# A change to a kernel

A Trainium2 kernel in raw Bass. Each change is traced through the code before it is run; then its result is given, and at the end why.

## The inputs

From the reference program:

~~~python
kernel_name = 'mk_seq_postln_d1_jaxref_r4_c37fb6'
~~~

The reference program's inputs, by name, type and shape:

~~~text
L0_attn_x: float32 [4, 2048, 256]
L0_attn_w_in: float32 [768, 256]
L0_attn_b_in: float32 [768]
L0_attn_w_out: float32 [256, 256]
L0_attn_b_out: float32 [256]
L0_attn_w1: float32 [1024, 256]
L0_attn_b1: float32 [1024]
L0_attn_w2: float32 [256, 1024]
L0_attn_b2: float32 [256]
L0_attn_ln1_g: float32 [256]
L0_attn_ln1_b: float32 [256]
L0_attn_ln2_g: float32 [256]
L0_attn_ln2_b: float32 [256]
L0_ffn_gate_W: float32 [8, 256]
L0_ffn_gate_b: float32 [8]
L0_ffn_wi_W: float32 [1024, 256]
L0_ffn_wi_b: float32 [1024]
L0_ffn_wo_W: float32 [256, 1024]
L0_ffn_wo_b: float32 [256]
L0_ffn_lora_A: float32 [8, 4, 256]
L0_ffn_lora_B: float32 [8, 1024, 4]
~~~

## The kernel

This version passes the check below. Parts that the changes do not touch are left out, as marked.

~~~python
from contextlib import ExitStack
import concourse.bass as bass
from concourse import mybir
F32 = mybir.dt.float32
F32R = mybir.dt.float32r
ALU = mybir.AluOpType
ACT = mybir.ActivationFunctionType
AX = mybir.AxisListType
P = 128
B, T, D = 4, 2048, 256
H, HD = 16, 16
STRIDE = 8
F = 1024
E, R = 8, 4
EPS = 1e-5
NT = T // P
KT = D // P
FT = F // P
NQ = NT // STRIDE
QW = NQ * P
AT = 2
NA = NT // AT
AW = AT * P
XB = 4
CT = 4
NC = NT // CT
CW = CT * P
PAIRS = H // 2
PR = 2 * HD
VW = HD + 1
HROWS = 3 * HD
SROWS = HROWS + 2
HALF = P // 2
UNITS = 2 * NQ
PIECES = T // 512
MPP = NQ * PIECES
KK = NT // 2
STEPS_B = PAIRS * KK
SLOTS = 3
EARLY = 2 * MPP
LEAD = MPP + MPP // 2
ER = E * R
UROWS = 3 * ER + 2
GW = 2 * (E + ER)
LAG = 2
RING = 3
ROWS = 3
PICKA, PICKB = 6, 6
NPICK = PICKA + PICKB
CHUNKS = [2, 3, 4, 5, 6, 7, 0, 1]
PLACE = {c: q for q, c in enumerate(CHUNKS)}
BLOCKS, PHASE = [], []
for _b in range(B):
    _beside = ([("F", _b - 1, 3)] if _b else []) + [("M", _b, 1)] + ([("M", _b - 1, 0)] if _b else []) + [("M", _b, 2), ("M", _b, 3)]
    BLOCKS += _beside
    PHASE += [("projection", _b)] * len(_beside)
    _beside = [("F", _b, 1)] + ([("F", _b - 1, 0)] if _b else []) + [("F", _b, 2)]
    BLOCKS += _beside
    PHASE += [("attention", _b)] * len(_beside)
BLOCKS += [("F", B - 1, 3), ("M", B - 1, 0), ("F", B - 1, 0)]
PHASE += [("tail", B - 1)] * 3
BLOCK_OF = {s: k for k, s in enumerate(BLOCKS)}
ITEMS = FT * len(BLOCKS)
ROW_OF = [k % ROWS for k in range(len(BLOCKS) - 1)] + [(len(BLOCKS) - 2) % ROWS]
def blocks_of(what, b):
    return [k for k, s in enumerate(PHASE) if s == (what, b)]
def build_steps():
    steps = []
    put = steps.append
    pending = []
    def down(half):
        if len(pending) <= LAG:
            return
        i = pending[0]
        put(("dn", i, half))
        if half == 1:
            pending.pop(0)
            if i % FT == FT - 1:
                put(("sum", i // FT))
    def drain():
        while pending:
            i = pending.pop(0)
            put(("dn", i, 0))
            put(("dn", i, 1))
            if i % FT == FT - 1:
                put(("sum", i // FT))
    def piece(b, q, part):
        c = CHUNKS[q]
        if part == 0:
            put(("pk", b, c))
            if q and CHUNKS[q - 1]:
                put(("stx", b, CHUNKS[q - 1]))
            elif q:
                put(("stq", b))
        elif part == 1:
            put(("pv", b, c, 0))
            put(("stk", b, c))
            if c:
                put(("xc", b, c))
            if q + 1 < NA:
                put(("pb", b, CHUNKS[q + 1]))
        else:
            if q + 1 < NA:
                put(("pt", b, CHUNKS[q + 1]))
            put(("pv", b, c, 1))
            put(("vx", b, c))
            if c == 0:
                put(("pq", b))
            if q + 2 < NA:
                put(("pa", b, CHUNKS[q + 2]))
            if q and q + XB - 1 < NA:
                put(("ldx", b, CHUNKS[q + XB - 1]))
    def pieces(b):
        return [(b, q, part) for q in range(NA) for part in range(3)]
    def out_chain(b):
        return [[("ot", b, PAIRS - 1)], [("ott", b)], [("opj", b)], [("stg", b)]]
    def after(k, f):
        if k < 0:
            return
        if f == 2:
            put(("la", k))
        elif f == 4:
            put(("lb", k))
        elif f == 5:
            put(("st", k))
    def rows_in(k, f, at):
        if f == 0 and BLOCKS[k][0] == "M":
            put(("ld", k))
        if f == at and k + 2 < len(BLOCKS) - 1 and BLOCKS[k + 2][0] == "F":
            put(("ld", k + 2))
    mine = [0]
    def mx(b):
        m = mine[0]
        if m < PAIRS * MPP:
            put(("mx", b, m // MPP, m % MPP))
            mine[0] += 1
            if m % MPP == MPP - 1:
                put(("ng", b, m // MPP))
    def projection(b):
        blocks = blocks_of("projection", b)
        todo = pieces(b)
        extra = {}
        first = 0
        if b == 0:
            k = blocks[0]
            for j in range(17):
                piece(*todo.pop(0))
                for s in {8: [("l2l", k)], 11: [("l2a", k)], 13: [("l2b", k)], 14: [("tn", k, 0)], 15: [("tn", k, 1)]}.get(j, []):
                    put(s)
            share = [2] * 4
        else:
            k = blocks[1]
            for j, s in enumerate(out_chain(b - 1)):
                extra.setdefault(j, []).extend(s)
            for j, s in {3: [("l2l", k)], 5: [("l2a", k)], 6: [("l2b", k)]}.items():
                extra.setdefault(j, []).extend(s)
            share = [2] * 7 + [4] + [2] * 4
        n = FT * len(blocks)
        ended = None
        for j in range(n):
            i = FT * blocks[0] + j
            k, f = i // FT, i % FT
            ready = k + 1 if k + 1 < len(BLOCKS) else None
            now = [todo.pop(0) for _ in range(min(share[j] if j < len(share) else 0, len(todo)))]
            put(("up", i, 0))
            put(("up", i, 1))
            pending.append(i)
            if now:
                piece(*now.pop(0))
            down(0)
            down(1)
            put(("ev", i))
            if b and j == 7:
                put(("tn", k + 1, 0))
            if now:
                piece(*now.pop(0))
            if b and j == 7:
                put(("tn", k + 1, 1))
            while now:
                piece(*now.pop(0))
            after(k - 1, f)
            rows_in(k, f, 7)
            for s in extra.get(j, []):
                put(s)
            if ended is None and not todo:
                ended = j
            if ended is not None:
                if j == ended + 1:
                    put(("stx", b, CHUNKS[-1]))
                if j in (ended + 2, ended + 4, ended + 6):
                    put(("kld", b, (j - ended) // 2 - 1))
                d = j - ended - 5
                if d >= 0 and (mine[0] < EARLY) and (d % 3 != 2 or n - j <= EARLY - mine[0]):
                    mx(b)
                if j == n - 4:
                    put(("mt", b, 0))
                    put(("mtd", b, 0))
            if not (b and j < FT):
                if BLOCKS[ready][0] == "M":
                    for s in {0: [("l2l", ready)], 3: [("l2a", ready)], 5: [("l2b", ready)], 6: [("tn", ready, 0)],
                              7: [("tn", ready, 1)]}.get(f, []):
                        put(s)
                else:
                    for s in {3: [("tn", ready, 0)], 4: [("tn", ready, 1), ("xw", ready)], 5: [("ga", ready)],
                              6: [("pick", ready, 0), ("pick", ready, 1)], 7: [("pi", ready)]}.get(f, []):
                        put(s)
        assert mine[0] == EARLY, mine
    def attention(b):
        blocks = blocks_of("attention", b)
        n = FT * len(blocks)
        def scores(s):
            put(("sc", b, s // KK, s % KK))
        def maxima(s):
            if mine[0] < s + LEAD + 1:
                mx(b)
        def weighted(s):
            if s >= 0:
                put(("at", b, s // KK, s % KK))
                if s % KK == KK - 1:
                    put(("or", b, s // KK))
        alone = []
        def turns(s):
            p, kk = s // KK, s % KK
            if p and kk == 2:
                alone.append([("ot", b, p - 1)])
            if kk == 4 and p + 1 < PAIRS:
                alone.append([("mt", b, p + 1), ("mtd", b, p + 1)])
        def turned_out():
            if alone:
                for one in alone.pop(0):
                    put(one)
        def moves(s):
            p, kk = s // KK, s % KK
            if kk == 1 and p and p + 2 < PAIRS:
                put(("kld", b, p + 2))
            if s == 4:
                put(("ldg", b))
            if b + 1 < B:
                if s == 6 * KK + 1:
                    for q in range(XB):
                        put(("ldx", b + 1, CHUNKS[q]))
                for at, one in ((53, ("pa", b + 1, CHUNKS[0])), (55, ("pb", b + 1, CHUNKS[0])), (58, ("pt", b + 1, CHUNKS[0])),
                                (60, ("pa", b + 1, CHUNKS[1]))):
                    if s == at:
                        put(one)
        def step(s):
            scores(s)
            maxima(s)
            weighted(s - 1)
            turns(s)
            moves(s)
        s = 0
        for quarter in range(4 * n):
            while s < STEPS_B and s * 4 * n <= quarter * STEPS_B:
                step(s)
                s += 1
            i, part = FT * blocks[0] + quarter // 4, quarter % 4
            k, f = i // FT, i % FT
            ready = k + 1
            if part == 0:
                put(("up", i, 0))
            elif part == 1:
                put(("up", i, 1))
                pending.append(i)
                after(k - 1, f)
                rows_in(k, f, 6)
                if f == 5:
                    put(("pick", ready, 0))
            elif part == 2:
                down(0)
                hook = {0: [("tn", ready, 0)], 3: [("tn", ready, 1), ("xw", ready)], 4: [("ga", ready)], 7: [("pi", ready)]}.get(f, [])
                for one in hook:
                    put(one)
                if not hook:
                    turned_out()
            else:
                put(("ev", i))
                down(1)
                turned_out()
                if f == 5:
                    put(("pick", ready, 1))
        assert s == STEPS_B and not alone
        weighted(STEPS_B - 1)
    def tail(b):
        first, middle, last = blocks_of("tail", b)
        def items(k, extra, ended):
            for f in range(FT):
                i = FT * k + f
                put(("up", i, 0))
                put(("up", i, 1))
                pending.append(i)
                down(0)
                down(1)
                put(("ev", i))
                after(ended, f)
                for s in extra.get(f, []):
                    put(s)
        chain = out_chain(b)
        items(first, {0: chain[0], 1: chain[1], 2: chain[2], 3: chain[3], 4: [("l2l", middle)], 5: [("ld", middle)], 7: [("l2a", middle)]}, first - 1)
        put(("l2b", middle))
        put(("tn", middle, 0))
        put(("tn", middle, 1))
        items(middle, {}, first)
        drain()
        put(("la", middle))
        put(("lb", middle))
        put(("tn", last, 0))
        put(("tn", last, 1))
        put(("xw", last))
        put(("ga", last))
        put(("pick", last, 0))
        put(("pick", last, 1))
        put(("pi", last))
        items(last, {}, -1)
        drain()
        put(("la", last))
        put(("lb", last))
        put(("st", last))
    for q in range(XB):
        put(("ldx", 0, CHUNKS[q]))
    put(("pa", 0, CHUNKS[0]))
    put(("pb", 0, CHUNKS[0]))
    put(("pt", 0, CHUNKS[0]))
    put(("pa", 0, CHUNKS[1]))
    put(("setup",))
    for b in range(B):
        mine[0] = 0
        projection(b)
        attention(b)
    tail(B - 1)
    return steps
STEPS = build_steps()
COUNT = {}
_kinds = {}
for _s in STEPS:
    _kinds[_s[0]] = _kinds.get(_s[0], 0) + 1
    assert _s not in COUNT, _s
    COUNT[_s] = _kinds[_s[0]]
def N(*step):
    return COUNT[step]
def before(*step):
    kind = [s for s in STEPS if s[0] == step[0]]
    return kind[COUNT[step] - 2]
LN, LN_STEPS = {}, []
for _s in STEPS:
    if _s[0] in ("l2a", "la"):
        LN[_s] = len(LN)
        LN_STEPS.append(_s)
NORMED, FINAL = {}, {}
for _s in STEPS:
    if _s[0] == "l2b" or (_s[0] == "lb" and BLOCKS[_s[1]][0] == "M"):
        NORMED[_s] = CT * (len(NORMED) + 1)
    elif _s[0] == "lb":
        FINAL[_s] = CT * (len(FINAL) + 1)
IN, MX, OUT, UP, DOWN, KQ = 3, 2, 4, 5, 6, 2
ALONE = ("tn", "ga", "pi", "mt", "ot", "ott", "opj")
BANK, EARLIER = {}, {}
_latest = {}
_beside = False
for _s in STEPS:
    _w = _s[0]
    if _w == "sc":
        _beside = True
    elif _w == "up" and _s[2] == 0 and PHASE[_s[1] // FT][0] != "attention":
        _beside = False
    _banks = []
    if _w in ALONE:
        _banks = [UP if _beside else OUT]
    elif _w == "pt":
        _banks = [IN]
# ... lines 371 to 376 left out
    elif _w == "sc":
        _banks = [0, 1]
    elif _w == "at" and _s[3] == 0:
        _banks = [OUT]
    elif _w == "up" and _s[2] == 0:
# ... lines 382 to 384 left out
    if _banks:
        BANK[_s] = _banks[0]
        EARLIER[_s] = []
        for _n in _banks:
            if _n in _latest and _latest[_n] not in EARLIER[_s]:
                EARLIER[_s].append(_latest[_n])
            _latest[_n] = _s
X1_STORE, XS_STORE, XLOAD = {}, {}, {}
# ... lines 393 to 405 left out
ROW_STORE, ROW_LOAD, ROW_FREE = {}, {}, {}
_n, _m = [0] * ROWS, [0] * ROWS
for _s in STEPS:
    if _s[0] == "st":
        _k = ROW_OF[_s[1]]
        _n[_k] += 1
        ROW_STORE[_s[1]] = (_k, 16 * _n[_k])
    if _s[0] == "ld":
        _k = ROW_OF[_s[1]]
        _m[_k] += 1
        ROW_LOAD[_s[1]] = (_k, 16 * _m[_k])
        ROW_FREE[_s[1]] = (_k, 16 * _n[_k])
KCP, KCP_AT = [0] * SLOTS, {}
# ... lines 419 to 423 left out
KCP = [_n // B for _n in KCP]
CVB = 9
BIASES = CVB + 1 + 9
D_SETUP = BIASES + 23 + 5 + 1
A_SETUP = 25
def setup_groups():
    g = [("wout", 0)]
    g += [("qk", k) for k in range(KT)] + [("vo", k) for k in range(KT)] + [("crow", 0)]
    for w in ("M", "F"):
        g += [("up" + w, i) for i in range(4)] + [("dn" + w, i) for i in range(4)]
    g += [("ga", 0), ("bst", 0), ("bst", 1)]
    return g
SG = setup_groups()
def attention_ffn_kernel(nc, x, w_in, b_in, w_out, b_out, w1, b1, w2, b2, ln1_g, ln1_b, ln2_g, ln2_b,
                         gate_W, gate_b, wi_W, wi_b, wo_W, wo_b, lora_A, lora_B, out):
    ctx = ExitStack()
    with ctx:
        top = [nc.sbuf_base]
        def place(name, shape, dt, at=None):
            size = 4
            for n in shape[1:]:
                size *= n
            size = -(-size // 32) * 32
            if at is None:
                at = -(-top[0] // 32) * 32
                top[0] = at + size
            return nc.alloc_sbuf_tensor_at(name, shape, dt, offset=at), at + size
        def keep(name, shape, dt=F32):
            return place(name, shape, dt)[0]
        def sem(name):
            return ctx.enter_context(nc.semaphore(name))
# ... lines 455 to 458 left out
        wdn = {"M": [keep(f"w2{s}", [P, FT, D], F32R) for s in "hl"],
               "F": [keep(f"wf{s}", [P, FT, D], F32R) for s in "hl"]}
        ga = keep("ga", [P, KT, GW], F32R)
        bst = keep("bst", [UROWS, F], F32R)
        ident = keep("ident", [P, P])
# ... lines 464 to 487 left out
        hid = [[keep(f"hid{i}{s}", [P, CW], F32R) for s in "hl"] for i in range(RING)]
        rows = [keep(f"rows{i}", [P, CT, D]) for i in range(ROWS)]
        ust = keep("ust", [UROWS, CW], F32R)
        us = keep("us", [P, CT, UROWS])
# ... lines 492 to 501 left out
        SLOT = 9216
# ... lines 503 to 514 left out
        qstage = [place(f"qstage{m}", [P, 2, QW], F32R, r1 + 2048 + 2048 * m)[0] for m in range(KT)]
        xn = [place(f"xn{i}", [P, D], F32, at)[0] for i, at in enumerate((r0 + 2 * SLOT + 8192, r1 + 7168))]
        x1o = [place(f"x1o{i}", [P, AT, D], F32, r1 + 8192 + 2048 * i)[0] for i in range(2)]
        end = r1 + 12288
        assert end <= nc.sbuf_usable_end, (end, nc.sbuf_usable_end)
        at = [at0]
        def stage(name, shape, dt=F32):
            t, at[0] = place(name, shape, dt, at[0])
            assert at[0] <= r0, (name, at[0], r0)
            return t
        nwin = stage("nwin", [P, 6, D])
# ... lines 526 to 539 left out
        ps = ctx.enter_context(nc.psum_tensor("ps", [P, 8, 512], F32))
        x1_d = nc.dram_tensor("x1_d", [B, P, NQ, STRIDE, D], F32, kind="Internal").ap()
        xs_d = nc.dram_tensor("xs_d", [B, P, NQ, STRIDE, D], F32, kind="Internal").ap()
        y_d = nc.dram_tensor("y_d", [B, P, NQ, STRIDE, D], F32, kind="Internal").ap()
        k_d = nc.dram_tensor("k_d", [H, HROWS, T], F32, kind="Internal").ap()
        q_d = nc.dram_tensor("q_d", [H, HROWS, QW], F32, kind="Internal").ap()
        ones_d = nc.dram_tensor("ones_d", [2, T], F32, kind="Internal").ap()
# ... lines 547 to 559 left out
        x1ld = sem("x1ld")
        rld = [sem(f"rld{i}") for i in range(ROWS)]
        rst = [sem(f"rst{i}") for i in range(ROWS)]
        astat_done, aaggr_done = sem("astat_done"), sem("aaggr_done")
        avare_done, arstd_done, anorm_done = sem("avare_done"), sem("arstd_done"), sem("anorm_done")
        stat_done, aggr_done = sem("stat_done"), sem("aggr_done")
        vare_done, rstd_done, norm_done, final_done = sem("vare_done"), sem("rstd_done"), sem("norm_done"), sem("final_done")
        xc_done, xb_done, xs_done = sem("xc_done"), sem("xb_done"), sem("xs_done")
        ta_done, tah_done, tal_done = sem("ta_done"), sem("tah_done"), sem("tal_done")
# ... lines 569 to 588 left out
        def rows_bc(v):
            return v.rearrange("(a d) -> a d", a=1).to_broadcast([P, v.shape[0]])
        def tiles_of(t):
            return t.rearrange("p (t j) d -> p t j d", t=2)
        def flat(t):
            return t.rearrange("p t d -> p (t d)")
        block = ctx.enter_context(nc.Block())
        @block.sync
        def _(sp):
# ... lines 598 to 618 left out
            def step(what, *a):
# ... lines 620 to 624 left out
                elif what == "ldx":
                    c = a[1]
                    q = PLACE[c]
                    if q >= XB:
                        k, n = XS_STORE[(b, CHUNKS[q - XB])]
                        sp.wait_ge(xsst[k], n)
                    elif b:
                        sp.wait_ge(score_done, N("sc", b - 1, 5, KK - 1))
                    k, n = XLOAD[(b, c)]
                    sp.dma_start(xin[k][:], x_v[b, :, :, c, :]).then_inc(xld[k], 16)
# ... lines 635 to 662 left out
                elif what == "kld":
                    p = a[1]
                    i = p % SLOTS
                    if p == 0:
                        n = N("pk", b, CHUNKS[-1])
                        for j in range(2):
                            sp.wait_ge(stw[j], 48 * KT * (n // 2))
                        sp.wait_ge(stq, 48 * KT * N("pq", b))
                        sp.wait_ge(vmm_done, N("vx", b, CHUNKS[-1]))
                        if b == 0:
                            sp.wait_ge(onesw, 16)
                    elif p == 2:
                        for j in range(XB):
                            sp.wait_ge(xsst[j], max(n for (bb, _), (k, n) in XS_STORE.items() if k == j and bb == b))
                    elif p >= SLOTS:
                        sp.wait_ge(score_done, N("sc", b, p - SLOTS, KK - 1))
                    for e in range(2):
                        head = 2 * p + e
# ... lines 681 to 684 left out
                        if p < SLOTS:
                            sp.dma_start(kslot[i][HALF * e + HROWS:HALF * e + SROWS, :].bitcast(F32), ones_d).then_inc(kcp[i], 16)
                elif what == "mtd":
                    p = a[1]
                    n = N("mt", b, p)
# ... lines 690 to 702 left out
                elif what == "l2l":
# ... lines 704 to 711 left out
                    if m > 1:
                        sp.wait_ge(turn_done, N("tn", before("l2l", a[0])[1], 1))
                    if PHASE[a[0]][1] and n == 1 or PHASE[a[0]][0] == "tail":
                        last = PHASE[a[0]][1] - (PHASE[a[0]][0] != "tail")
                        sp.wait_ge(av_done, N("at", last, PAIRS - 1, KK - 1))
                    sp.dma_start(tiles_of(x1in[:]), x1_d[bb, :, :, 2 * n:2 * n + 2, :]).then_inc(x1ld, 16)
                elif what == "ld":
# ... lines 719 to 734 left out
                elif what == "st":
                    w, bb, n = BLOCKS[a[0]]
                    if w == "M":
                        sp.wait_ge(norm_done, NORMED[("lb", a[0])])
                    else:
                        sp.wait_ge(final_done, FINAL[("lb", a[0])])
                    k, _ = ROW_STORE[a[0]]
                    dst = y_d if w == "M" else o_v
# ... lines 743 to 748 left out
        def _(pool):
# ... lines 750 to 758 left out
            def step(what, *a):
# ... lines 760 to 767 left out
                elif what == "xc":
# ... lines 769 to 777 left out
                    nc.gpsimd.tensor_tensor(x1o[(n - 1) % 2][:], x_c[:], crow[:, None, :].to_broadcast([P, AT, D]), ALU.add
                                            ).then_inc(xc_done, 1)
                    pool.wait_ge(anorm_done, AT * N("pb", b, c))
                    pool.wait_ge(xc_done, n)
                    nc.gpsimd.tensor_tensor(x_c[:], x_c[:], brow[:, None, :].to_broadcast([P, AT, D]), ALU.add).then_inc(xb_done, 1)
# ... lines 783 to 817 left out
                elif what == "xw":
                    pool.wait_ge(turn_done, N("tn", a[0], 1))
                    y = rows[ROW_OF[a[0]]]
                    nc.gpsimd.tensor_tensor(y[:], y[:], wob[:, None, :].to_broadcast([P, CT, D]), ALU.add).then_inc(xw_done, 1)
# ... lines 822 to 828 left out
        def _(act):
# ... lines 830 to 860 left out
            def step(what, *a):
# ... lines 862 to 864 left out
                elif what == "pt":
# ... lines 866 to 869 left out
                    elif b and PLACE[a[1]] == 0:
                        act.wait_ge(score_done, N("sc", b - 1, 6, KK - 1))
                    nc.scalar.activation(xt[(n - 1) % 2][0][:].rearrange("p k n -> p (k n)"), ps[:, IN, :],
                                         ACT.Copy).then_inc(tah_done, 1)
                elif what == "pk":
# ... lines 875 to 879 left out
                    if b and PLACE[a[1]] == 0:
                        act.wait_ge(score_done, N("sc", b - 1, PAIRS - 1, KK - 1))
                    for m in range(KT):
                        nc.scalar.activation(kst[i][:, m, :], ps[:, KQ, AW * m:AW * (m + 1)],
                                             ACT.Identity, bias=cols[:, BIN + KT + m:BIN + KT + m + 1]).then_inc(kh_done, 1)
                elif what == "vx":
                    c = a[1]
                    act.wait_ge(vmm_done, N("vx", b, c))
                    if b and PLACE[c] == 0:
                        act.wait_ge(av_done, N("at", b - 1, PAIRS - 1, KK - 1))
                    elif PLACE[c] == 0:
                        act.wait_ge(onesw, 16)
# ... lines 892 to 909 left out
                elif what == "sc":
                    n = N("sc", *a)
                    act.wait_ge(score_done, n)
                    if a[1:] == (0, 0):
                        act.wait_ge(turn_done, N("tn", BLOCK_OF[("M", b, 3)], 1))
                    elif a[1:] == (0, 1):
                        if b:
# ... lines 917 to 921 left out
                elif what == "tn":
                    k, part = a
                    act.wait_ge(turn_done, N("tn", k, part))
                    if k >= 2 and part == 0:
                        act.wait_ge(up_done, FT * (k - 1))
                    nc.scalar.activation(turned[k % 2][0][:, part, :], ps[:, BANK[(what, *a)], :], ACT.Copy).then_inc(turnh_done, 1)
                elif what == "ott":
                    act.wait_ge(ott_done, N("ott", b))
                    if b:
                        act.wait_ge(oproj_done, b)
                    act.wait_ge(av_done, N("at", b, PAIRS - 1, KK - 1))
                    nc.scalar.activation(ot[0][:].rearrange("p k q -> p (k q)"), ps[:, BANK[(what, *a)], :], ACT.Copy).then_inc(oth_done, 1)
                elif what == "ga":
# ... lines 935 to 940 left out
                elif what == "pi":
                    n = N("pi", a[0])
                    act.wait_ge(pickt_done, n)
                    if n > 1:
                        act.wait_ge(up_done, FT * (before("pi", a[0])[1] + 1))
                    nc.scalar.activation(ust[:], ps[0:UROWS, BANK[(what, *a)], :], ACT.Copy).then_inc(ust_done, 1)
                elif what == "up" and a[1] == 1:
# ... lines 948 to 965 left out
        def _(dve):
            def setup():
                chain = [0]
                def link(ins, hold=True):
                    chain[0] += 1
                    ins.then_inc(d_setup, 1)
                    if hold:
                        dve.wait_ge(d_setup, chain[0])
# ... lines 974 to 1008 left out
                        link(nc.vector.scalar_tensor_tensor(out=wup["M"][1][:, kt, o:o + 512], in0=bank,
                                                            scalar=cols[:, G2 + kt:G2 + kt + 1], in1=wup["M"][0][:, kt, o:o + 512],
                                                            op0=ALU.mult, op1=ALU.subtract), False)
                    elif what == "upF":
                        kt, o = i // 2, 512 * (i % 2)
                        link(nc.vector.tensor_tensor(wup["F"][1][:, kt, o:o + 512], bank, wup["F"][0][:, kt, o:o + 512],
                                                     ALU.subtract), False)
# ... lines 1016 to 1032 left out
                assert chain[0] == D_SETUP, chain[0]
                dve.wait_ge(pe_setup, len(SG))
                dve.wait_ge(a_setup, A_SETUP)
            def ln_a(k, y):
# ... lines 1037 to 1040 left out
                if k >= 2:
                    what, blk = LN_STEPS[k - 2]
                    if what == "la" and BLOCKS[blk][0] == "F":
                        dve.wait_ge(final_done, FINAL[("lb", blk)])
                    else:
                        dve.wait_ge(norm_done, NORMED[("l2b" if what == "l2a" else "lb", blk)])
                for i in range(CT):
                    nc.vector.bn_aggr(mv[:, j, i, :], stats[:, j, i, :]).then_inc(aggr_done, 1)
# ... lines 1049 to 1052 left out
            def ln_b(k, y):
                j = k % 2
                dve.wait_ge(rstd_done, k + 1)
                for i in range(CT):
                    nc.vector.tensor_scalar(y[:, i, :], y[:, i, :], mv[:, j, i, 0:1], rstd[:, j, i:i + 1],
                                            ALU.subtract, ALU.mult).then_inc(norm_done, 1)
            def pick(k, part):
                g = N("ga", k)
                if part == 0:
                    dve.wait_ge(gatec_done, g)
                steps = [NPICK * (g - 1) + PICKA * part]
                def then(ins, steps=steps):
                    ins.then_inc(pick_done, 1)
                    steps[0] = steps[0] + 1
                    dve.wait_ge(pick_done, steps[0])
# ... lines 1068 to 1087 left out
            def step(what, *a):
                b = a[0] if a else None
                if what == "setup":
                    setup()
                elif what == "pa":
                    c = a[1]
                    n = N("pa", b, c)
                    i = (n - 1) % 2
                    k, v = XLOAD[(b, c)]
# ... lines 1097 to 1103 left out
                    nc.vector.tensor_scalar(avare[:, i, :], amv[:, i, :, 1], EPS, None, ALU.add).then_inc(avare_done, 1)
                elif what == "pb":
                    c = a[1]
                    n = N("pb", b, c)
                    i = (n - 1) % 2
                    dve.wait_ge(arstd_done, n)
# ... lines 1110 to 1150 left out
                elif what == "ng":
# ... lines 1152 to 1164 left out
                    nc.vector.tensor_tensor(negs[:, :, 1, :].bitcast(F32R), best, negs[:, :, 0, :], ALU.subtract).then_inc(negs_done, 1)
                elif what == "or":
                    p = a[1]
                    n = N("or", *a)
                    dve.wait_ge(av_done, KK * n)
                    if p:
                        dve.wait_ge(oturn_done, n - 1)
# ... lines 1172 to 1200 left out
                elif what == "l2b":
                    ln_b(LN[("l2a", *a)], x1in)
                elif what == "tn":
                    k, part = a
                    dve.wait_ge(turnh_done, N("tn", k, part))
                    nc.vector.tensor_tensor(turned[k % 2][1][:, part, :], ps[:, BANK[(what, *a)], :], turned[k % 2][0][:, part, :],
                                            ALU.subtract).then_inc(turnl_done, 1)
                elif what == "sum":
                    k = a[0]
                    y = rows[ROW_OF[k]]
                    if BLOCKS[k][0] == "M":
                        i, v = ROW_LOAD[k]
                        dve.wait_ge(rld[i], v)
                    else:
                        dve.wait_ge(xw_done, N("xw", k))
                    for h in range(2):
                        dve.wait_ge(half_done if h == 0 else down_done, FT * (k + 1))
                        part = flat(y[:, 2 * h:2 * h + 2, :])
                        nc.vector.tensor_tensor(part, part, ps[:, DOWN + h, :], ALU.add).then_inc(sum_done, 1)
                    dve.wait_ge(sum_done, 2 * (k + 1))
                elif what == "la":
                    ln_a(LN[("la", *a)], rows[ROW_OF[a[0]]])
                elif what == "lb" and BLOCKS[a[0]][0] == "M":
                    ln_b(LN[("la", *a)], rows[ROW_OF[a[0]]])
                elif what == "pick":
                    pick(*a)
            for s in STEPS:
                step(*s)
        @block.tensor
        def _(pe):
            mm = nc.tensor.matmul
            def three(o, l, r, start, stop):
                mm(o, l[0], r[0], start=start, stop=False, skip_group_check=True)
                mm(o, l[0], r[1], start=False, stop=False, skip_group_check=True)
                return mm(o, l[1], r[0], start=False, stop=stop, skip_group_check=True)
            def setup():
                n_a = n_d = 0
                freed = []
                for k, (what, i) in enumerate(SG):
                    if k == IN:
                        pe.wait_ge(tal_done, 1)
                    if k >= 8:
                        pe.wait_ge(a_setup, freed[k - 8][0])
                        pe.wait_ge(d_setup, BIASES + freed[k - 8][1])
                    n_a += {"wout": 2, "crow": 0}.get(what, 1)
                    n_d += what != "bst"
                    freed.append((n_a, n_d))
                    o = ps[:, k % 8, :]
                    def turn(col, src, rows=P, n=P):
                        return nc.tensor.transpose(o[0:n, col:col + rows], src, ident[0:rows, 0:rows])
# ... lines 1251 to 1275 left out
                    elif what in ("dnM", "dnF"):
                        pe.wait_ge(wload[5 if what == "dnM" else 7], 16)
                        w = nw2 if what == "dnM" else nwo
                        for f in range(2):
                            for m in range(2):
                                last = turn(D * f + P * m, w[:, m, P * (2 * i + f):P * (2 * i + f) + P])
                    elif what == "ga":
                        pe.wait_ge(wload[8], 32)
                        for m in range(KT):
# ... lines 1285 to 1292 left out
            def bank_free(*s):
                for what, *a in EARLIER.get(s, []):
                    if what == "pt":
                        pe.wait_ge(tal_done, N(what, *a))
# ... lines 1297 to 1306 left out
                    elif what == "sc":
                        pe.wait_ge(exp_done, N(what, *a))
                    elif what == "at":
                        pe.wait_ge(oraw_done, N("or", a[0], a[1]))
                    elif what == "up":
                        pe.wait_ge(act_done, a[0] + 1)
                    elif what == "dn":
                        pe.wait_ge(sum_done, 2 * (a[0] // FT) + a[1] + 1)
                    elif what == "tn":
                        pe.wait_ge(turnl_done, N(what, *a))
                    elif what == "mt":
                        pe.wait_ge(mt_done, N(what, *a))
                    elif what == "ot":
# ... lines 1320 to 1322 left out
                    elif what == "opj":
                        pe.wait_ge(x1g_done, N(what, *a))
                    elif what == "ga":
                        pe.wait_ge(gatec_done, N(what, *a))
                    elif what == "pi":
                        pe.wait_ge(ust_done, N(what, *a))
            def step(what, *a):
# ... lines 1330 to 1333 left out
                bank_free(what, *a)
                bank = BANK.get((what, *a))
                if what == "pt":
                    n = N("pt", b, a[1])
# ... lines 1338 to 1367 left out
                elif what == "mx":
# ... lines 1369 to 1376 left out
                    last.then_inc(maxmm_done, 1)
                elif what == "mt":
                    pe.wait_ge(negs_done, 2 * N("ng", *a))
                    nc.tensor.transpose(ps[0:2 * UNITS, bank, 0:P], negs[:].rearrange("p e h t -> p (e h t)"), ident[:]
                                        ).then_inc(mturn_done, 1)
                elif what == "sc":
                    p, kk = a[1:]
                    if kk == 0:
                        pe.wait_ge(mcp, 32 * N("mt", b, p))
                    for i in range(2):
                        at = P * (2 * kk + i)
                        for e in range(2):
                            half = slice(HALF * e, HALF * e + SROWS)
                            last = mm(ps[:, e, QW * i:QW * i + QW], kslot[p % SLOTS][half, at:at + P], qslot[p % SLOTS][half, :],
                                      start=True, stop=True)
                    last.then_inc(score_done, 1)
                elif what == "at":
                    p, kk = a[1:]
                    n = N("at", *a)
                    pe.wait_ge(exp_done, n)
                    for i in range(2):
                        for e in range(2):
                            v = ((2 * kk + i) * H + 2 * p + e) * VW
                            at = PR * (2 * i + e)
                            last = mm(ps[at:at + PR, OUT, 0:QW], vals[:, v:v + PR], prob[(n - 1) % 2][:, e, i, :],
                                      start=kk == 0, stop=kk == KK - 1)
                    last.then_inc(av_done, 1)
                elif what == "ot":
                    pe.wait_ge(oraw_done, N("or", *a))
                    for t in range(NQ):
                        last = mm(ps[:, bank, 2 * PR * t:2 * PR * (t + 1)], oraw[:, P * t:P * t + P], fold[:], start=t == 0, stop=True,
                                  skip_group_check=True)
                    last.then_inc(oturn_done, 1)
                elif what == "ott":
                    pe.wait_ge(otok_done, NQ * N("ot", b, PAIRS - 1))
                    for k in range(KT):
                        for t in range(NQ):
                            last = nc.tensor.transpose(ps[:, bank, QW * k + P * t:QW * k + P * t + P], otok[:, t, P * k:P * k + P], ident[:])
                    last.then_inc(ott_done, 1)
                elif what == "opj":
                    pe.wait_ge(oth_done, N("ott", b))
                    pe.wait_ge(otl_done, N("ott", b))
                    for t in range(NQ):
                        for k in range(KT):
                            last = three(ps[:, bank, D * t:D * t + D], [o[:, k, P * t:P * t + P] for o in ot],
                                         [w[:, k, :] for w in wo], t == 0 and k == 0, k == KT - 1)
                    last.then_inc(oproj_done, 1)
                elif what == "tn":
                    k, part = a
                    if BLOCKS[k][0] == "M":
                        y = x1in
                        pe.wait_ge(norm_done, NORMED[("l2b", k)])
                    elif k in ROW_LOAD:
                        i, v = ROW_LOAD[k]
                        y = rows[i]
                        pe.wait_ge(rld[i], v)
                    else:
                        y = rows[ROW_OF[k]]
                        pe.wait_ge(norm_done, NORMED[("lb", k - 1)])
                    for i in range(CT):
                        last = nc.tensor.transpose(ps[:, bank, P * i:P * i + P], y[:, i, P * part:P * part + P], ident[:])
                    last.then_inc(turn_done, 1)
                elif what == "ga":
                    k = a[0]
                    pe.wait_ge(turnl_done, N("tn", k, 1))
                    t = turned[k % 2]
                    for i in range(CT):
                        for m in range(KT):
                            for h in range(2):
                                last = mm(ps[:, bank, GW * i:GW * i + GW], t[h][:, m, P * i:P * i + P], ga[:, m, :],
                                          start=i == 0 and m == 0 and h == 0, stop=m == KT - 1 and h == 1, skip_group_check=True)
                    last.then_inc(gate_done, 1)
                elif what == "pi":
                    pe.wait_ge(pick_done, NPICK * N("ga", *a))
                    for i in range(CT):
                        last = nc.tensor.transpose(ps[0:UROWS, bank, P * i:P * i + P], us[:, i, :], ident[:])
                    last.then_inc(pickt_done, 1)
                elif what == "up":
                    i, k = a
                    blk, f = i // FT, i % FT
                    w = BLOCKS[blk][0]
                    if f == 0:
                        pe.wait_ge(turnl_done, N("tn", blk, k))
                    last = three(ps[:, UP, :], [t[:, k, P * f:P * f + P] for t in wup[w]], [t[:, k, :] for t in turned[blk % 2]],
                                 k == 0, w == "M" and k == KT - 1)
                    if w == "F" and k == KT - 1:
                        if f == 0:
                            pe.wait_ge(ust_done, N("pi", blk))
                        last = mm(ps[:, UP, :], bst[:, P * f:P * f + P], ust[:], start=False, stop=True, skip_group_check=True)
                    if k == KT - 1:
                        last.then_inc(up_done, 1)
                elif what == "dn":
                    i, h = a
                    blk, f = i // FT, i % FT
                    pe.wait_ge(lo_done, i + 1)
                    for j in range(2):
                        at = P * (2 * h + j)
                        last = three(ps[:, DOWN + h, D * j:D * j + D], [t[:, at:at + P] for t in hid[i % RING]],
                                     [t[:, f, :] for t in wdn[BLOCKS[blk][0]]], f == 0 and j == 0, f == FT - 1)
                    last.then_inc(half_done if h == 0 else down_done, 1)
            for s in STEPS:
                step(*s)
_INS = ["L0_attn_x", "L0_attn_w_in", "L0_attn_b_in", "L0_attn_w_out", "L0_attn_b_out", "L0_attn_w1", "L0_attn_b1",
        "L0_attn_w2", "L0_attn_b2", "L0_attn_ln1_g", "L0_attn_ln1_b", "L0_attn_ln2_g", "L0_attn_ln2_b",
        "L0_ffn_gate_W", "L0_ffn_gate_b", "L0_ffn_wi_W", "L0_ffn_wi_b", "L0_ffn_wo_W", "L0_ffn_wo_b",
        "L0_ffn_lora_A", "L0_ffn_lora_B"]
def kernel(**inputs):
# ... lines 1484 to 1488 left out
    for name in _INS:
        a = _np.ascontiguousarray(inputs[name])
        arrays[f"in_{name}"] = a
        args.append(nc.dram_tensor(f"in_{name}", a.shape, mybir.dt.from_np(a.dtype), kind="ExternalInput").ap())
    args.append(nc.dram_tensor("out_0", (B, T, D), F32, kind="ExternalOutput").ap())
# ... lines 1494 to 1497 left out
~~~

## The check

Each version is built for the chip and then run in the instruction-level simulator with its race detector on. The run must end, and the outputs must be finite and agree with the reference within bounds. A version can fail by a data race, a semaphore race, a deadlock, NaN or inf, wrong values, a read of memory that it has not written, or a refusal by the build. The simulator fills memory that was never written with NaN and refuses most reads of bytes that still belong to an earlier tile. The race detector takes semaphore waits and drains, with what follows from them, as order. Queue order serves between TensorE's matmuls and transposes, except in the row-tile case below; on another engine it does not order a compute instruction's write after an earlier compute instruction's read, whatever the distance. It also counts as data races, when nothing orders them, two engines on one PSUM bank and 32-partition quadrant, reads included; two matmuls from different row tiles of one tiling mode into one bank and quadrant; and two Pool instructions in which different Q7 cores both read or both write the same 16 partitions, the cores being counted from each operand's start partition. A wait on an engine's compute instruction covers its earlier compute instructions. Most reads of SBUF or PSUM bytes last written under another tensor's name are refused, padding included.

## Change 1, to the kernel above

~~~diff
--- before.py
+++ after.py
@@ -54,14 +54,14 @@
     _beside = ([("F", _b - 1, 3)] if _b else []) + [("M", _b, 1)] + ([("M", _b - 1, 0)] if _b else []) + [("M", _b, 2), ("M", _b, 3)]
     BLOCKS += _beside
     PHASE += [("projection", _b)] * len(_beside)
-    _beside = [("F", _b, 1)] + ([("F", _b - 1, 0)] if _b else []) + [("F", _b, 2)]
+    _beside = [("F", _b, 1)] + ([("F", _b - 1, 0)] if _b else []) + ([("F", _b, 2)] if _b + 1 < B else [])
     BLOCKS += _beside
     PHASE += [("attention", _b)] * len(_beside)
-BLOCKS += [("F", B - 1, 3), ("M", B - 1, 0), ("F", B - 1, 0)]
-PHASE += [("tail", B - 1)] * 3
+BLOCKS += [("F", B - 1, 3), ("M", B - 1, 0), ("F", B - 1, 2), ("F", B - 1, 0)]
+PHASE += [("tail", B - 1)] * 4
 BLOCK_OF = {s: k for k, s in enumerate(BLOCKS)}
 ITEMS = FT * len(BLOCKS)
-ROW_OF = [k % ROWS for k in range(len(BLOCKS) - 1)] + [(len(BLOCKS) - 2) % ROWS]
+ROW_OF = [k % ROWS for k in range(len(BLOCKS) - 1)] + [(len(BLOCKS) - 3) % ROWS]
 def blocks_of(what, b):
     return [k for k, s in enumerate(PHASE) if s == (what, b)]
 def build_steps():
@@ -87,6 +87,8 @@
     def piece(b, q, part):
         c = CHUNKS[q]
         if part == 0:
+            if q + 1 < NA:
+                put(("pb", b, CHUNKS[q + 1]))
             put(("pk", b, c))
             if q and CHUNKS[q - 1]:
                 put(("stx", b, CHUNKS[q - 1]))
@@ -95,10 +97,10 @@
         elif part == 1:
             put(("pv", b, c, 0))
             put(("stk", b, c))
+            if q + 2 < NA:
+                put(("pa", b, CHUNKS[q + 2]))
             if c:
                 put(("xc", b, c))
-            if q + 1 < NA:
-                put(("pb", b, CHUNKS[q + 1]))
         else:
             if q + 1 < NA:
                 put(("pt", b, CHUNKS[q + 1]))
@@ -106,8 +108,6 @@
             put(("vx", b, c))
             if c == 0:
                 put(("pq", b))
-            if q + 2 < NA:
-                put(("pa", b, CHUNKS[q + 2]))
             if q and q + XB - 1 < NA:
                 put(("ldx", b, CHUNKS[q + XB - 1]))
     def pieces(b):
@@ -126,7 +126,7 @@
     def rows_in(k, f, at):
         if f == 0 and BLOCKS[k][0] == "M":
             put(("ld", k))
-        if f == at and k + 2 < len(BLOCKS) - 1 and BLOCKS[k + 2][0] == "F":
+        if f == at and PHASE[k][0] != "tail" and k + 2 < len(BLOCKS) - 1 and BLOCKS[k + 2][0] == "F":
             put(("ld", k + 2))
     mine = [0]
     def mx(b):
@@ -221,12 +221,12 @@
         alone = []
         def turns(s):
             p, kk = s // KK, s % KK
-            if p and kk == 2:
+            if p and kk == 3:
                 alone.append([("ot", b, p - 1)])
             if kk == 4 and p + 1 < PAIRS:
-                alone.append([("mt", b, p + 1), ("mtd", b, p + 1)])
-        def turned_out():
-            if alone:
+                alone.insert(0, [("mt", b, p + 1), ("mtd", b, p + 1)])
+        def turned_out(hook):
+            if alone and (alone[0][0][0] == "mt" or not hook):
                 for one in alone.pop(0):
                     put(one)
         def moves(s):
@@ -249,7 +249,7 @@
             weighted(s - 1)
             turns(s)
             moves(s)
-        s = 0
+        s, hook = 0, []
         for quarter in range(4 * n):
             while s < STEPS_B and s * 4 * n <= quarter * STEPS_B:
                 step(s)
@@ -264,25 +264,25 @@
                 pending.append(i)
                 after(k - 1, f)
                 rows_in(k, f, 6)
-                if f == 5:
-                    put(("pick", ready, 0))
             elif part == 2:
                 down(0)
-                hook = {0: [("tn", ready, 0)], 3: [("tn", ready, 1), ("xw", ready)], 4: [("ga", ready)], 7: [("pi", ready)]}.get(f, [])
+                hook = {0: [("tn", ready, 0)], 2: [("tn", ready, 1), ("xw", ready)], 4: [("ga", ready)], 6: [("pi", ready)]}.get(f, [])
                 for one in hook:
                     put(one)
                 if not hook:
-                    turned_out()
+                    turned_out(hook)
             else:
                 put(("ev", i))
+                turned_out(hook)
                 down(1)
-                turned_out()
+                if f == 4:
+                    put(("pick", ready, 0))
                 if f == 5:
                     put(("pick", ready, 1))
         assert s == STEPS_B and not alone
         weighted(STEPS_B - 1)
     def tail(b):
-        first, middle, last = blocks_of("tail", b)
+        first, middle, third, last = blocks_of("tail", b)
         def items(k, extra, ended):
             for f in range(FT):
                 i = FT * k + f
@@ -300,18 +300,11 @@
         put(("l2b", middle))
         put(("tn", middle, 0))
         put(("tn", middle, 1))
-        items(middle, {}, first)
-        drain()
-        put(("la", middle))
-        put(("lb", middle))
-        put(("tn", last, 0))
-        put(("tn", last, 1))
-        put(("xw", last))
-        put(("ga", last))
-        put(("pick", last, 0))
-        put(("pick", last, 1))
-        put(("pi", last))
-        items(last, {}, -1)
+        items(middle, {0: [("ld", third)], 3: [("tn", third, 0)], 4: [("tn", third, 1), ("xw", third)], 5: [("ga", third)],
+                       6: [("pick", third, 0), ("pick", third, 1)], 7: [("pi", third)]}, first)
+        items(third, {2: [("la", middle)], 4: [("lb", middle)], 5: [("tn", last, 0)], 6: [("tn", last, 1), ("xw", last), ("ga", last)],
+                      7: [("pick", last, 0), ("pick", last, 1), ("pi", last)]}, -1)
+        items(last, {}, third)
         drain()
         put(("la", last))
         put(("lb", last))
@@ -1432,7 +1425,7 @@
                         pe.wait_ge(rld[i], v)
                     else:
                         y = rows[ROW_OF[k]]
-                        pe.wait_ge(norm_done, NORMED[("lb", k - 1)])
+                        pe.wait_ge(norm_done, NORMED[("lb", k - 2)])
                     for i in range(CT):
                         last = nc.tensor.transpose(ps[:, bank, P * i:P * i + P], y[:, i, P * part:P * part + P], ident[:])
                     last.then_inc(turn_done, 1)
~~~

### Trace

**1. Hunks**
- a. `BLOCKS`: `("F",3,2)` moves from the last attention phase to the tail, and the tail has 4 blocks. `ROW_OF` of the last block becomes `(len-3) % ROWS`. Touches `rows`, `turned`, `rld`, `rst`.
- b. `piece`: `pb` of the next chunk moves to the head of part 0, and `pa` of chunk q+2 moves to part 1. Touches `xin`, `xld`, `xsst`, `amv`, `xn`.
- c. `rows_in`: tail guard.
- d. `turns`, `turned_out`: `ot` is queued at kk 3, `mt` goes to the front. Touches bank `UP`, `negs`, `oraw`.
- e. Attention hooks: `tn` 1 at f=2, `pi` at f=6, `pick` 0 at f=4. Touches `ust`, `us`, bank 5.
- f. `tail`: new order.
- g. TensorE `tn` waits on `("lb", k - 2)`.

**2. Block numbers.** Batch 0 is blocks 0–4, batch 1 is 5–12 and batch 2 is 13–20. Batch 3 has projection 21–25 and attention 26 (F,3,1) and 27 (F,2,0). The tail is 28 (F,3,3), 29 (M,3,0), 30 (F,3,2), 31 (F,3,0). Rows are 26→2, 27→0, 28→1, 29→2, 30→0, and 31→29%3=2, the rows of middle. `rows_in` is not called from `tail`, so hunk c alters nothing. `ld 28` comes from k=26, f=6. At k=27, block 29 is "M", so nothing is loaded. No step is duplicated.

**3. `pa` against its load.** `pa` of place q+2 now stands in part 1 of piece q. `ldx` of place q+3 is put in part 2 of piece q, so place r is loaded in piece r-3, part 2 (places 0–3 at the start). `pa(r)` is in piece r-2, after that load.

`ldx` of place q+3 waits on `xsst` of place q-1, whose `stx` is put in part 0 of piece q. Chunk 0 (place 6) has no `stx`, but only places up to 3 are waited on. No cycle forms.

**4. Order on VectorE.** Before the change it is pb(1), pa(2), pb(2), pa(3), and it is the same after. Buffer `i = (n - 1) % 2` alternates as before. The distances to other VectorE steps shrink: pb(q+1) now precedes the VectorE part of `pk(q)`.

Does `pb(q+1)` overwrite `xn` before `pt(q)` has read it? `xn` has two tiles, and `anorm_done` counts `AT * N("pb")`. `pt(q)` is put in part 2 of piece q-1, directly before the new place of `pb(q+1)`. The body of `pb` after `dve.wait_ge(arstd_done, n)` is left out. The VectorE part of `pt(q)` precedes it in the queue in both versions, and `tal_done` exists for it, but its waits are not printed. This stays open.

**5. `pa(q+2)` reuses `amv`/`avare` slot i of chunk q.** Earlier, `pb(q)` was followed by `pb(q+1)` and then `pa(q+2)`, and that sequence holds. `pa(q+2)` now comes before `xc(q)` and `pt(q+1)`. `xc` waits `anorm_done, AT * N("pb", b, c)`, which is chunk q and unchanged. The waits that cover the read of slot i by `pb(q)` are in left-out lines.

**6. Last attention with n = 16.** There are 64 quarters for 64 steps, and `s * 64 <= quarter * 64` gives one step per quarter. So kk = quarter % 8, part = kk % 4, f is even for kk 0–3 and odd for kk 4–7.
- kk=3 queues `ot`. Part 3 runs `turned_out(hook)` with the hook of even f (0, 2, 4, 6), which is non-empty, so `ot` stays.
- kk=4 puts `mt` in front.
- kk=6 (odd f, hook empty) pops `mt`, and kk=7 pops `ot`.
- At p=7 there is no `mt`, and `ot(6)` pops at kk=6.

`alone` ends empty. `mt(p+1)` precedes `sc(p+1,0)`. `or(p)` is put at step 8(p+1), after `ot(p-1)`, so `dve.wait_ge(oturn_done, n - 1)` can be met.

**7. `ng` against `mt`.** With MPP=8, LEAD=12 and EARLY=16, `mx` fires when mine < s+13. The first firing is at s=4 (m=16), so m = s+12. `ng(2)` comes at s=11 and `ng(p+2)` at s = 8p+11.

`mt(p+1)` is queued at s=8p+4, and `ng(p+1)` came at 8p+3, except that `ng(0)` and `ng(1)` come in projection. It pops at 8p+6, before `ng(p+2)` rewrites `negs`. `negs_done >= 2 * N("ng")` can be met.

**8. Attention with n = 24 or 16 for b < 3.** Batch 0 now has blocks 3 and 4, n=16 as before, and follows step 6. For n=24, step s runs at quarter ceil(1.5 s), so p spans 12 quarters.
- kk=3 lands at quarter 12p+5, kk=4 at 12p+6.
- At 12p+6 (part 2, item 3p+1) or 12p+7, `mt` pops.
- For p=0 the item is 1, the hook is empty, and `mt` pops at once.
- For p=1 the item is 4 with a hook, so `mt` pops at quarter 19. Item 5 has an empty hook, and `ot` pops at quarter 22, before step 16 at quarter 24.
- For p=7 the item is 22, f=6, with a hook, so `ot(6)` is held at quarters 90 and 91. It pops at 94 (f=7).

The assert holds.

**9. Bank 5 sharing.** `ALONE` steps use `UP` beside attention. They are put at part 2 or 3, after `("up", i, 1)`. `bank_free` waits `act_done >= i+1` for an earlier `up`, and the next `up` waits on the latest alone step through `EARLIER`. These tables are built from `STEPS` and follow the new order. The `ot` branch of `bank_free` is left out.

**10. `pi` at f=6 overwrites `ust`.** `ust` is a single buffer. TensorE reads it in every `("up", i, 1)` of an "F" block: `mm(ps[:, UP, :], bst[...], ust[:], ...)`. ScalarE's `pi` for block k+1 waits `up_done >= FT * (before("pi")[1] + 1)`.

In batch 0, block 3 is (F,0,1), and `pi 3` came in projection. `pi 4` is now put at f=6, part 2 of block 3, and ScalarE waits `up_done >= 32`. That value needs `("up", 31, 1)`, item f=7, which is later in the TensorE queue.

**11. What stands before `up 31`.** `("up", 31, 0)` takes bank `UP` and runs `bank_free`. With n=16, f=6 is even and the hook is `pi`. At part 3 (kk=3) the head of `alone` is `ot`, so nothing pops. The latest user of bank 5 is therefore `pi 4`, and TensorE runs `pe.wait_ge(ust_done, N("pi", 4))`.

ScalarE increments `ust_done` only after `up_done >= 32`, and TensorE reaches 32 only after `ust_done`. That is a cycle. The bank line for `up` (382–384) is left out, but the matmul writes `ps[:, UP, :]`.

The cycle also closes through printed lines. ScalarE, blocked in `pi`, never runs its later `sc` activations. TensorE's `at` step of the next quarter but one waits `exp_done >= n` for the `sc` put after `pi`. `pi 4` is at quarter 26, `sc` step 27 follows it, and `at` step 27 is put at quarter 28, before `up 31` part 1 at quarter 29. TensorE blocks there. In the old order, `pi` at f=7 part 2 followed the last `up`.

**12. Tail, briefly.** `pi third` waits `up_done >= 8*29`, which is already met. `pi last` at f=7 of third follows `up` f=7. `sum 29` is put at f=1 of third, before `la middle` at f=2. `NORMED[("lb", 29)]` exists for k=31. `ld 30` into row 0 follows `st 27`, which is put in `items(first)`. These places are never reached.

**13. Weighing.** The cycle of steps 10 and 11 is certain on every schedule, in batch 0's attention. A race from the moved `pa`/`pb` would be met earlier, but the printed lines do not show one. The forecast is a deadlock on `up_done` in ScalarE's `pi`.

Verdict before the run: it deadlocks (chance of passing: 2 in 100).

### Result

The version deadlocked.

~~~text
DeadlockException: Deadlock detected!
simulate(): machine quiescent with 26 timeline(s) still parked — deadlock:
  core 0 I-10447: parked on SemWait { wait: SyncWait { sync_type: semaphore, id: 178, ant_name: Some("exp_done"), wait_mode: sem_ge_imm, wait_value: Some(28), wait_reg: None }, receive_overhead_ns: 29 }
  core 0 I-1405: parked on SemWait { wait: SyncWait { sync_type: semaphore, id: 198, ant_name: Some("hi_done"), wait_mode: sem_ge_imm, wait_value: Some(31), wait_reg: None }, receive_overhead_ns: 35 }
[cut]
~~~

## Trying a fix

Steps 10 and 11 hold: `pi 4` waits `up_done` 32, and ScalarE stays there. `exp_done` 28 is TensorE's `at` step 27; `hi_done` 31 is item 30, likely ScalarE's `ev` behind `pi`. The message is cut. `pi` must follow f=7's second `up` without becoming a hook, which would hold `ot`.

~~~diff
--- before.py
+++ after.py
@@ -267,5 +267,5 @@
             elif part == 2:
                 down(0)
-                hook = {0: [("tn", ready, 0)], 2: [("tn", ready, 1), ("xw", ready)], 4: [("ga", ready)], 6: [("pi", ready)]}.get(f, [])
+                hook = {0: [("tn", ready, 0)], 2: [("tn", ready, 1), ("xw", ready)], 4: [("ga", ready)]}.get(f, [])
                 for one in hook:
                     put(one)
@@ -280,4 +280,6 @@
                 if f == 5:
                     put(("pick", ready, 1))
+                if f == 7:
+                    put(("pi", ready))
         assert s == STEPS_B and not alone
         weighted(STEPS_B - 1)
~~~

At f=7, part 3, all eight `up` items of the block stand before `pi`, so its `up_done` wait can be met. With f=6 and f=7 free of hooks, `ot(6)` leaves at f=6 and `alone` ends empty for n=16 and n=24. Bank `UP` may now serve `mt`, `ot` and `pi` in one item, ordered by `EARLIER`. The left-out waits around the moved `pa` and `pb`, and the new tail, remain the risk. Chance of passing: 83 in 100.

The patched version passed the check.

The run confirms that moving `pi` past `("up", i, 1)` of f=7 cures the deadlock; the patched version was not run on a chip. The reading "`exp_done` 28 is TensorE's `at` step 27" is false: `scores(s)` precedes `weighted(s - 1)`, so `bank_free` of `sc` step 28 waits first. The `hi_done` owner was guessed from left-out lines. Only the earlier `pi` is given up. No run tested the other hunks alone.

## Why change 1 failed

The deciding rule comes from the code: a wait must not need a step queued behind something it blocks. The Trainium skill (PSUM — Partial Sum Buffer) states that ScalarE's queue is strict FIFO. Before the change, the f=7 hook protected these lines under the same wait. A chip would hang too (not run): the Trainium skill (Debugging Trainium Hangs) lists unsatisfiable semaphore waits as a cause.

The trace in hindsight. Step 10 decided it; the second cycle of step 11 is the one that closed.

Step 11, "TensorE blocks there", is one step late: `step` puts `scores(28)` before `weighted(27)`, and `bank_free` of that `sc` already waits for the same count. The `ust_done` cycle of step 11 is never reached, because `("up", 31, 0)` follows step 28; it rested on left-out bank lines. Step 4, "directly before", is false: `pv` and `vx` stand between `pt(q)` and `pb(q+1)`.

Steps 4, 5 and 9 rested on left-out lines. The patched version keeps the `pa`/`pb` moves and the new tail, so those doubts close for the checker, not for the chip.

To carry over. When a step moves earlier in a shared schedule that every engine walks in order, recompute each of its wait values and locate the step that supplies that count. If that step is queued later and depends on work behind the waiting step, the run deadlocks.
